# A change to a kernel

A Trainium2 kernel in raw Bass. Each change is traced through the code before it is run; then its result is given, and at the end why.

## The inputs

From the reference program:

~~~python
kernel_name = 'mk_dlrm_tower_d1_rec_r8_2b36f3'
~~~

The reference program's inputs, by name, type and shape:

~~~text
dense_ctx: float32 [2048, 16]
ids: int32 [2048, 16]
tbl_0: float32 [1250, 256]
tbl_1: float32 [12500, 256]
tbl_2: float32 [1000, 256]
tbl_3: float32 [12500, 256]
tbl_4: float32 [1250, 256]
tbl_5: float32 [1250, 256]
tbl_6: float32 [12500, 256]
tbl_7: float32 [12500, 256]
tbl_8: float32 [1000, 256]
tbl_9: float32 [12500, 256]
tbl_10: float32 [1250, 256]
tbl_11: float32 [12500, 256]
tbl_12: float32 [1250, 256]
tbl_13: float32 [12500, 256]
tbl_14: float32 [1000, 256]
tbl_15: float32 [1000, 256]
W_top1: float32 [64, 512]
b_top1: float32 [512]
W_top2: float32 [512, 256]
b_top2: float32 [256]
W_top3: float32 [256, 1]
L0_rec_Ws: float32 [3, 16, 256]
L0_rec_bs: float32 [3, 16]
~~~

## The kernel

This version passes the check below.

~~~python
from contextlib import ExitStack
import numpy as np
import concourse.bass as bass
from concourse import mybir
FP32 = mybir.dt.float32
INT32 = mybir.dt.int32
UINT32 = mybir.dt.uint32
ALU = mybir.AluOpType
ACT = mybir.ActivationFunctionType
AX = mybir.AxisListType
VOCABS = [1250, 12500, 1000, 12500, 1250, 1250, 12500, 12500, 1000, 12500, 1250, 12500, 1250, 12500, 1000, 1000]
P = 128
BATCH = 2048
F = 16
E = 256
LAYERS = 3
EC = E // P
ROWS = P // F
TILES = BATCH // ROWS
QUAD = 4
QUADS = TILES // QUAD
GROUP = 16
SLOTS = GROUP // QUAD
GROUPS = TILES // GROUP
BLOCKS = QUAD * EC * ROWS
WRAP = F + F // 2
SHIFTS = F // 2
PAIRS = SHIFTS * F + F // 2
PAIR_TILES = 2
HALVES = QUAD // PAIR_TILES
LAG1 = SLOTS + 3
LAG2 = 3 * SLOTS + 1
DENSE = 16
HID1, HID2 = 512, 256
CHUNK = 512
CHUNKS = BATCH // CHUNK
CHUNK_TILES = TILES // CHUNKS
H1 = HID1 // P
H2 = HID2 // P
PER_TILE = EC * ROWS
DVE_BLOCKS = (BLOCKS, BLOCKS, BLOCKS, BLOCKS - PER_TILE // 2)
POOL_SLOTS = [j for j in range(SLOTS) if DVE_BLOCKS[j] < BLOCKS]
RELUS0 = QUAD + 1
def at_least(eng, sem, value):
    if not isinstance(value, int) or value > 0:
        eng.wait_ge(sem, value)
def exists(n, count):
    return not isinstance(n, int) or 0 <= n < count
def build(nc, tables, ids_t, id_top, id_base, w_cols, biases, ident, block_ones, own_field,
          unpack_sel, dense_t, w_top1, b_top1, w_top2, b_top2, w_top3, y_out):
    ctx = ExitStack()
    with ctx:
        def sb(name, shape, dt=FP32):
            return ctx.enter_context(nc.sbuf_tensor(name, shape, dt))
        def ps(name, shape):
            return ctx.enter_context(nc.psum_tensor(name, shape, FP32))
        def sem(name):
            return ctx.enter_context(nc.semaphore(name))
        emb = sb("emb", [P, SLOTS, QUAD * E])
        emb_t = sb("emb_t", [P, SLOTS, BLOCKS * WRAP])
        prods = sb("prods", [P, 2, QUAD, EC * ROWS * PAIRS])
        relu0 = sb("relu0", [P, QUAD, PAIRS - F])
        own0 = sb("own0", [P, GROUP, F])
        own_sum0 = sb("own_sum0", [P, GROUP])
        proj = sb("proj", [P, TILES, 2, F])
        outer = sb("outer", [P, 2, 2, QUAD, F * F])
        z_all = sb("z_all", [P, LAYERS, TILES])
        z_diag = sb("z_diag", [P, 2, GROUP * F])
        z_rep = sb("z_rep", [P, 2, GROUP * F])
        ids_sb = sb("ids_sb", [P, TILES], INT32)
        rows_sb = sb("rows_sb", [P, TILES], INT32)
        rows_now = sb("rows_now", [P, GROUP], UINT32)
        id_lim = sb("id_lim", [P, 2], INT32)
        id_lim_f = sb("id_lim_f", [P, 2])
        w_sb = sb("w_sb", [P, LAYERS, EC, 2, 2 * F])
        bias_sb = sb("bias_sb", [P, LAYERS])
        ident_sb = sb("ident_sb", [P, P])
        ones_sb = sb("ones_sb", [P, P])
        own_sb = sb("own_sb", [P, F])
        unpack_sb = sb("unpack_sb", [P, LAYERS, ROWS, LAYERS * F])
        h0 = sb("h0", [LAYERS * F + DENSE, BATCH])
        w1_sb = sb("w1_sb", [LAYERS * F + DENSE, HID1])
        b1_sb = sb("b1_sb", [P, H1])
        w2_sb = sb("w2_sb", [P, H1, HID2])
        b2_sb = sb("b2_sb", [P, H2])
        w3_sb = sb("w3_sb", [P, H2])
        y_sb = sb("y_sb", [1, 2, CHUNK])
        h1 = sb("h1", [P, H1, CHUNK])
        h2 = sb("h2", [P, H2, CHUNK])
        turn_ps = ps("turn_ps", [P, 2, QUAD * E])
        sum_ps = ps("sum_ps", [P, HALVES, 512])
        proj_ps = ps("proj_ps", [P, 512])
        rep_ps = ps("rep_ps", [P, 512])
        ids_in = sem("ids_in")
        consts_in = sem("consts_in")
        top_in = sem("top_in")
        dve_setup = sem("dve_setup")
        rows_ready = sem("rows_ready")
        rows_copied = sem("rows_copied")
        gathered = [sem(f"gathered{j}") for j in range(SLOTS)]
        turned = sem("turned")
        emb_t_ready = sem("emb_t_ready")
        prods_dve = sem("prods_dve")
        prods_pool = sem("prods_pool")
        sums_done = sem("sums_done")
        relu0_ready = sem("relu0_ready")
        own_sum_ready = sem("own_sum_ready")
        proj_done = sem("proj_done")
        proj_ready = sem("proj_ready")
        z0_ready = sem("z0_ready")
        z_ready = [None, sem("z_ready1"), sem("z_ready2")]
        diag_ready = [sem(f"diag_ready{k}") for k in range(2)]
        rep_done = [sem(f"rep_done{k}") for k in range(2)]
        rep_ready = [sem(f"rep_ready{k}") for k in range(2)]
        outer_ready = [sem(f"outer_ready{k}") for k in range(2)]
        unpacked = sem("unpacked")
        h0_ready = sem("h0_ready")
        h1_done = sem("h1_done")
        h1_ready = sem("h1_ready")
        h2_done = sem("h2_done")
        h2_ready = sem("h2_ready")
        y_done = sem("y_done")
        y_ready = sem("y_ready")
        y_stored = sem("y_stored")
        N_CONSTS = 6
        N_TOP = 6
        LAST = GROUPS + 4
        def made(g, j):
            return 2 * (g * SLOTS + j + 1)
        def made_pool(g, j):
            return 2 * (g * len(POOL_SLOTS) + len([s for s in POOL_SLOTS if s <= j]))
        def before(g, j, by):
            return g + (j - by) // SLOTS, (j - by) % SLOTS
        def multiply(eng, j, b0, b1, own, done):
            x = emb_t[:, j, :].rearrange("p (n w) -> p n w", w=WRAP)[:, b0:b1, :]
            out = prods[:, j % 2, :, :].rearrange("p t (n k) -> p (t n) k", k=PAIRS)[:, b0:b1, :]
            step = [list(d) for d in x.ap]
            shifted = bass.AP(x.tensor, x.offset, [step[0], step[1], [1, SHIFTS], [1, F]])
            same = own[:, b0:b1, :]
            every = same[:, :, 0:F].rearrange("p n (u f) -> p n u f", u=1).broadcast_to([P, b1 - b0, SHIFTS, F])
            eng.tensor_tensor(out[:, :, 0:SHIFTS * F].rearrange("p n (s f) -> p n s f", f=F), every, shifted,
                              ALU.mult).then_inc(done, 1)
            eng.tensor_tensor(out[:, :, SHIFTS * F:], same[:, :, 0:F // 2], x[:, :, F // 2:F], ALU.mult).then_inc(done, 1)
        def quad_waits(eng, g, j):
            eng.wait_ge(emb_t_ready, 2 * (g * SLOTS + j + 1))
            at_least(eng, sums_done, HALVES * (g * SLOTS + j - 1))
        def outer_products(eng, k, g, j):
            if exists(g, GROUPS):
                q = g * SLOTS + j
                eng.wait_ge(rep_ready[k], g + 1)
                at_least(eng, z_ready[k + 1], QUAD * (q - 1))
                y = proj[:, bass.ds(q * QUAD, QUAD), k, :]
                y = y.rearrange("p t (f u) -> p t f u", u=1).broadcast_to([P, QUAD, F, F])
                z = z_rep[:, k, j * QUAD * F:(j + 1) * QUAD * F].rearrange("p (t u f) -> p t u f", u=1, f=F)
                z = z.broadcast_to([P, QUAD, F, F])
                out = outer[:, k, j % 2, :, :].rearrange("p t (f g) -> p t f g", g=F)
                eng.tensor_tensor(out, y, z, ALU.mult).then_inc(outer_ready[k], 1)
        def spread(eng, k, g):
            if exists(g, GROUPS):
                if k == 0:
                    eng.wait_ge(z0_ready, g + 1)
                else:
                    eng.wait_ge(z_ready[1], (g + 1) * GROUP)
                at_least(eng, rep_ready[k], g)
                z = z_all[:, k, bass.ds(g * GROUP, GROUP)].rearrange("p (t u) -> p t u", u=1).broadcast_to([P, GROUP, F])
                m = own_sb[:].rearrange("p (u f) -> p u f", u=1).broadcast_to([P, GROUP, F])
                eng.tensor_tensor(z_diag[:, k, :].rearrange("p (t f) -> p t f", f=F), z, m, ALU.mult).then_inc(diag_ready[k], 1)
        block = ctx.enter_context(nc.Block())
        @block.sync
        def _(sp):
            sp.dma_start(ids_sb[:], ids_t).then_inc(ids_in, 16)
            sp.dma_start(id_lim[:, 0:1], id_top).then_inc(ids_in, 16)
            sp.dma_start(id_lim[:, 1:2], id_base).then_inc(ids_in, 16)
            sp.dma_start(ident_sb[:], ident).then_inc(consts_in, 16)
            sp.dma_start(w_sb[:], w_cols).then_inc(consts_in, 16)
            sp.dma_start(bias_sb[:], biases).then_inc(consts_in, 16)
            sp.dma_start(ones_sb[:], block_ones).then_inc(consts_in, 16)
            sp.dma_start(own_sb[:], own_field).then_inc(consts_in, 16)
            sp.dma_start(unpack_sb[:], unpack_sel).then_inc(consts_in, 16)
            sp.dma_start(h0[LAYERS * F:, :], dense_t).then_inc(top_in, 16)
            sp.dma_start(w1_sb[:], w_top1).then_inc(top_in, 16)
            sp.dma_start(b1_sb[:], b_top1).then_inc(top_in, 16)
            sp.dma_start(w2_sb[:], w_top2).then_inc(top_in, 16)
            sp.dma_start(b2_sb[:], b_top2).then_inc(top_in, 16)
            sp.dma_start(w3_sb[:], w_top3).then_inc(top_in, 16)
            for c in range(CHUNKS):
                sp.wait_ge(y_ready, c + 1)
                sp.dma_start(y_out[:, c * CHUNK:(c + 1) * CHUNK], y_sb[:, c % 2, :]).then_inc(y_stored, 16)
                sp.wait_ge(y_stored, 16 * (c + 1))
        @block.gpsimd
        def _(pool):
            pool.wait_ge(rows_ready, 1)
            def take_rows(g, j):
                if exists(g, GROUPS):
                    q = g * SLOTS + j
                    at_least(pool, turned, q - SLOTS + 1)
                    at_least(pool, gathered[j], g * QUAD * 16)
                    nc.gpsimd.tensor_copy(rows_now[:, j * QUAD:(j + 1) * QUAD],
                                          rows_sb[:, bass.ds(q * QUAD, QUAD)].bitcast(UINT32)).then_inc(rows_copied, 1)
            def rows_taken(g, j):
                if exists(g, GROUPS):
                    pool.wait_ge(rows_copied, g * SLOTS + j + 1)
            def gather(g, j):
                if exists(g, GROUPS):
                    for i in range(QUAD):
                        nc.gpsimd.indirect_dma_start(
                            out=emb[:, j, i * E:(i + 1) * E], out_offset=None, in_=tables,
                            in_offset=bass.IndirectOffsetOnAxis(ap=rows_now[:, j * QUAD + i:j * QUAD + i + 1], axis=0),
                        ).then_inc(gathered[j], 16)
            def products(g, j):
                if exists(g, GROUPS) and j in POOL_SLOTS:
                    quad_waits(pool, g, j)
                    multiply(nc.gpsimd, j, DVE_BLOCKS[j], BLOCKS, emb_t[:, j, :].rearrange("p (n w) -> p n w", w=WRAP), prods_pool)
            def step(g):
                for j in range(SLOTS):
                    g3, j3 = before(g, j, -3)
                    take_rows(g3, j3)
                    rows_taken(g3, j3)
                    g1, j1 = before(g, j, -1)
                    products(g1, j1)
                    outer_products(nc.gpsimd, 0, *before(g, j, LAG1))
                    gather(g3, j3)
                    outer_products(nc.gpsimd, 1, *before(g, j, LAG2))
            for j in range(3):
                take_rows(0, j)
            rows_taken(0, 2)
            for j in range(3):
                gather(0, j)
            pool.wait_ge(consts_in, N_CONSTS * 16)
            products(0, 0)
            for g in range(4):
                step(g)
            with pool.Fori(4, GROUPS - 1) as g:
                step(g)
            for g in range(GROUPS - 1, LAST):
                step(g)
        @block.vector
        def _(dve):
            dve.wait_ge(ids_in, 3 * 16)
            nc.vector.tensor_copy(id_lim_f[:], id_lim[:]).then_inc(dve_setup, 1)
            dve.wait_ge(dve_setup, 1)
            nc.vector.tensor_scalar(rows_sb[:], ids_sb[:], 0.0, id_lim_f[:, 0:1], ALU.max, ALU.min).then_inc(dve_setup, 1)
            dve.wait_ge(dve_setup, 2)
            nc.vector.tensor_scalar(rows_sb[:], rows_sb[:], id_lim_f[:, 1:2], None, ALU.add).then_inc(rows_ready, 1)
            dve.wait_ge(consts_in, N_CONSTS * 16)
            def finish0(g):
                if exists(g, GROUPS):
                    dve.wait_ge(relu0_ready, RELUS0 * SLOTS * (g + 1))
                    nc.vector.tensor_reduce(own_sum0[:], own0[:], AX.X, ALU.add).then_inc(own_sum_ready, 1)
                    dve.wait_ge(own_sum_ready, g + 1)
                    z = z_all[:, 0, bass.ds(g * GROUP, GROUP)]
                    nc.vector.scalar_tensor_tensor(out=z, in0=z, scalar=2.0, in1=own_sum0[:],
                                                   op0=ALU.mult, op1=ALU.add).then_inc(z0_ready, 1)
            def products(g, j):
                if exists(g, GROUPS):
                    quad_waits(dve, g, j)
                    multiply(nc.vector, j, 0, DVE_BLOCKS[j], turn_ps[:, j % 2, :].rearrange("p (n f) -> p n f", f=F), prods_dve)
            def step(g):
                for j in range(SLOTS):
                    products(*before(g, j, -1))
                    if j == 0:
                        spread(nc.vector, 1, g - 3)
                        finish0(g - 1)
                    if j == 1:
                        spread(nc.vector, 0, g - 1)
            products(0, 0)
            for g in range(4):
                step(g)
            with dve.Fori(4, GROUPS - 1) as g:
                step(g)
            for g in range(GROUPS - 1, LAST):
                step(g)
        @block.scalar
        def _(act):
            act.wait_ge(consts_in, N_CONSTS * 16)
            def take_turned(g, j):
                if exists(g, GROUPS):
                    q = g * SLOTS + j
                    act.wait_ge(turned, q + 1)
                    at_least(act, prods_dve, made(g - 1, j))
                    if j in POOL_SLOTS:
                        at_least(act, prods_pool, made_pool(g - 1, j))
                    at_least(act, proj_done, g)
                    src = turn_ps[:, j % 2, :].rearrange("p (n f) -> p n f", f=F)
                    out = emb_t[:, j, :].rearrange("p (n w) -> p n w", w=WRAP)
                    nc.scalar.copy(out[:, :, 0:F], src).then_inc(emb_t_ready, 1)
                    nc.scalar.copy(out[:, :, F:WRAP], src[:, :, 0:F // 2]).then_inc(emb_t_ready, 1)
            def take_proj(g):
                if exists(g, GROUPS):
                    act.wait_ge(proj_done, g + 1)
                    nc.scalar.copy(proj[:, bass.ds(g * GROUP, GROUP), :, :],
                                   proj_ps[:].rearrange("p (k t f) -> p t k f", k=2, f=F)).then_inc(proj_ready, 1)
            def relu_pairs(g, j):
                if exists(g, GROUPS):
                    q = g * SLOTS + j
                    for i in range(QUAD):
                        h, t = i // PAIR_TILES, i % PAIR_TILES
                        act.wait_ge(sums_done, HALVES * q + h + 1)
                        nc.scalar.activation(relu0[:, i, :], sum_ps[:, h, t * PAIRS + F:(t + 1) * PAIRS], ACT.Relu,
                                             bias=bias_sb[:, 0:1], accum_out=z_all[:, 0, bass.ds(q * QUAD + i, 1)]).then_inc(relu0_ready, 1)
                    at_least(act, own_sum_ready, g)
                    own = sum_ps[:, :, 0:PAIR_TILES * PAIRS].rearrange("p h (t k) -> p h t k", k=PAIRS)[:, :, :, 0:F]
                    nc.scalar.activation(own0[:, j * QUAD:(j + 1) * QUAD, :].rearrange("p (h t) f -> p h t f", h=HALVES), own,
                                         ACT.Relu, bias=bias_sb[:, 0:1]).then_inc(relu0_ready, 1)
            def relu_outer(k, g, j):
                if exists(g, GROUPS):
                    q = g * SLOTS + j
                    act.wait_ge(outer_ready[k], q + 1)
                    for i in range(QUAD):
                        x = outer[:, k, j % 2, i, :]
                        nc.scalar.activation(x, x, ACT.Relu, bias=bias_sb[:, k + 1:k + 2],
                                             accum_out=z_all[:, k + 1, bass.ds(q * QUAD + i, 1)]).then_inc(z_ready[k + 1], 1)
            def take_rep(k, g):
                if exists(g, GROUPS):
                    act.wait_ge(rep_done[k], g + 1)
                    at_least(act, outer_ready[k], g * SLOTS)
                    nc.scalar.copy(z_rep[:, k, :], rep_ps[:, 0:GROUP * F]).then_inc(rep_ready[k], 1)
            def step(g):
                for j in range(SLOTS):
                    relu_pairs(*before(g, j, 1))
                    take_turned(*before(g, j, -2))
                    if j == 3:
                        take_rep(0, g - 1)
                    if j == 1:
                        take_rep(1, g - 3)
                    relu_outer(0, *before(g, j, LAG1 + 1))
                    relu_outer(1, *before(g, j, LAG2 + 1))
                    if j == 2:
                        take_proj(g)
            take_turned(0, 0)
            take_turned(0, 1)
            for g in range(4):
                step(g)
            with act.Fori(4, GROUPS - 1) as g:
                step(g)
            for g in range(GROUPS - 1, LAST):
                step(g)
            act.wait_ge(top_in, N_TOP * 16)
            for c in range(CHUNKS):
                act.wait_ge(unpacked, c + 1)
                nc.scalar.copy(h0[0:LAYERS * F, c * CHUNK:(c + 1) * CHUNK], rep_ps[0:LAYERS * F, :]).then_inc(h0_ready, 1)
                for i in range(H1):
                    act.wait_ge(h1_done, c * H1 + i + 1)
                    if c > 0:
                        act.wait_ge(h2_done, c * H2)
                    nc.scalar.activation(h1[:, i, :], turn_ps[:, i // 2, i % 2 * 512:(i % 2 + 1) * 512], ACT.Relu,
                                         bias=b1_sb[:, i:i + 1]).then_inc(h1_ready, 1)
                for i in range(H2):
                    act.wait_ge(h2_done, c * H2 + i + 1)
                    if c > 0:
                        act.wait_ge(y_done, c)
                    nc.scalar.activation(h2[:, i, :], sum_ps[:, i, :], ACT.Relu, bias=b2_sb[:, i:i + 1]).then_inc(h2_ready, 1)
                act.wait_ge(y_done, c + 1)
                if c >= 2:
                    act.wait_ge(y_stored, 16 * (c - 1))
                nc.scalar.copy(y_sb[:, c % 2, :], proj_ps[0:1, :]).then_inc(y_ready, 1)
        @block.tensor
        def _(pe):
            pe.wait_ge(consts_in, N_CONSTS * 16)
            def turn(g, j):
                if exists(g, GROUPS):
                    q = g * SLOTS + j
                    pe.wait_ge(gathered[j], (g + 1) * QUAD * 16)
                    at_least(pe, emb_t_ready, 2 * (q - 1))
                    at_least(pe, prods_dve, made(*before(g, j, 2)))
                    for i in range(QUAD * EC):
                        last = nc.tensor.transpose(turn_ps[:, j % 2, i * P:(i + 1) * P], emb[:, j, i * P:(i + 1) * P], ident_sb[:])
                    last.then_inc(turned, 1)
            def sum_pairs(g, j):
                if exists(g, GROUPS):
                    q = g * SLOTS + j
                    pe.wait_ge(prods_dve, made(g, j))
                    if j in POOL_SLOTS:
                        pe.wait_ge(prods_pool, made_pool(g, j))
                    for h in range(HALVES):
                        at_least(pe, relu0_ready, RELUS0 * q)
                        x = prods[:, j % 2, h * PAIR_TILES:(h + 1) * PAIR_TILES, :]
                        x = x.rearrange("p t (c r k) -> p c r t k", c=EC, r=ROWS)
                        for c in range(EC):
                            for odd in range(2):
                                for s in range(ROWS // 2):
                                    last = nc.tensor.matmul(
                                        sum_ps[s * 2 * F:(s + 1) * 2 * F, h, 0:PAIR_TILES * PAIRS], w_sb[:, 0, c, odd, :],
                                        x[:, c, 2 * s + odd, :, :], start=c == 0 and odd == 0, stop=c == EC - 1 and odd == 1)
                        last.then_inc(sums_done, 1)
            def project(g):
                if exists(g, GROUPS):
                    pe.wait_ge(emb_t_ready, 2 * SLOTS * (g + 1))
                    at_least(pe, proj_ready, g)
                    x = emb_t[:].rearrange("p q (t c r w) -> p c r (q t) w", t=QUAD, c=EC, r=ROWS)
                    for k in range(2):
                        for c in range(EC):
                            for odd in range(2):
                                for s in range(ROWS // 2):
                                    last = nc.tensor.matmul(
                                        proj_ps[s * 2 * F:(s + 1) * 2 * F, k * GROUP * F:(k + 1) * GROUP * F],
                                        w_sb[:, k + 1, c, odd, :], x[:, c, 2 * s + odd, :, 0:F],
                                        start=c == 0 and odd == 0, stop=c == EC - 1 and odd == 1)
                    last.then_inc(proj_done, 1)
            def repeat_z(k, g):
                if exists(g, GROUPS):
                    pe.wait_ge(diag_ready[k], g + 1)
                    if k == 0:
                        at_least(pe, rep_ready[1], g - 1)
                    else:
                        pe.wait_ge(rep_ready[0], min(g + 2, GROUPS) if isinstance(g, int) else g + 2)
                    nc.tensor.matmul(rep_ps[:, 0:GROUP * F], ones_sb[:], z_diag[:, k, :], start=True, stop=True).then_inc(rep_done[k], 1)
            def step(g):
                for j in range(SLOTS):
                    turn(*before(g, j, -2))
                    if j == 1:
                        repeat_z(1, g - 3)
                    if j == 2:
                        repeat_z(0, g - 1)
                    sum_pairs(g, j)
                    if j == 1:
                        project(g)
            turn(0, 0)
            turn(0, 1)
            for g in range(4):
                step(g)
            with pe.Fori(4, GROUPS - 1) as g:
                step(g)
            for g in range(GROUPS - 1, LAST):
                step(g)
            pe.wait_ge(top_in, N_TOP * 16)
            pe.wait_ge(z_ready[2], TILES)
            pe.wait_ge(rep_ready[1], GROUPS)
            for c in range(CHUNKS):
                if c > 0:
                    pe.wait_ge(h0_ready, c)
                for r in range(ROWS):
                    for k in range(LAYERS):
                        last = nc.tensor.matmul(rep_ps[0:LAYERS * F, r * CHUNK_TILES:(r + 1) * CHUNK_TILES], unpack_sb[:, k, r, :],
                                                z_all[:, k, c * CHUNK_TILES:(c + 1) * CHUNK_TILES], start=k == 0, stop=k == LAYERS - 1)
                last.then_inc(unpacked, 1)
                pe.wait_ge(h0_ready, c + 1)
                for i in range(H1):
                    if c > 0:
                        pe.wait_ge(h1_ready, (c - 1) * H1 + i + 1)
                    nc.tensor.matmul(turn_ps[:, i // 2, i % 2 * 512:(i % 2 + 1) * 512], w1_sb[:, i * P:(i + 1) * P],
                                     h0[:, c * CHUNK:(c + 1) * CHUNK], start=True, stop=True).then_inc(h1_done, 1)
                for i in range(H2):
                    if c > 0:
                        pe.wait_ge(h2_ready, (c - 1) * H2 + i + 1)
                    for a in range(H1):
                        pe.wait_ge(h1_ready, c * H1 + a + 1)
                        last = nc.tensor.matmul(sum_ps[:, i, :], w2_sb[:, a, i * P:(i + 1) * P], h1[:, a, :],
                                                start=a == 0, stop=a == H1 - 1)
                    last.then_inc(h2_done, 1)
                if c > 0:
                    pe.wait_ge(y_ready, c)
                for i in range(H2):
                    pe.wait_ge(h2_ready, c * H2 + i + 1)
                    last = nc.tensor.matmul(proj_ps[0:1, :], w3_sb[:, i:i + 1], h2[:, i, :], start=i == 0, stop=i == H2 - 1)
                last.then_inc(y_done, 1)
def shape_constants():
    row_of = np.arange(P) // F
    unpack = np.zeros((ROWS, F, LAYERS, ROWS, LAYERS, F), np.float32)
    for r in range(ROWS):
        for k in range(LAYERS):
            unpack[r, range(F), k, r, k, range(F)] = 1.0
    return dict(
        id_top=np.tile(np.array(VOCABS, np.int32) - 1, ROWS).reshape(P, 1),
        id_base=np.tile(np.cumsum([0] + VOCABS[:-1]).astype(np.int32), ROWS).reshape(P, 1),
        ident=np.eye(P, dtype=np.float32), block_ones=(row_of[:, None] == row_of[None, :]).astype(np.float32),
        own_field=np.tile(np.eye(F, dtype=np.float32), (ROWS, 1)),
        unpack_sel=unpack.reshape(P, LAYERS, ROWS, LAYERS * F))
def kernel(**inputs):
    import concourse.bacc as bacc
    from concourse.bass_utils import run_bass_kernel_spmd
    x = {name: np.asarray(a) for name, a in inputs.items()}
    ids = x["ids"].reshape(ROWS, TILES, F).transpose(0, 2, 1).reshape(P, TILES)
    w = x["L0_rec_Ws"].reshape(LAYERS, F, EC, P).transpose(3, 0, 2, 1)
    w_cols = np.zeros((P, LAYERS, EC, 2, 2 * F), w.dtype)
    w_cols[:, :, :, 0, :F] = w
    w_cols[:, :, :, 1, F:] = w
    dense = x["dense_ctx"].reshape(ROWS, CHUNKS, CHUNK_TILES, DENSE).transpose(3, 1, 0, 2).reshape(DENSE, BATCH)
    const = shape_constants()
    arrays = {
        "tables": np.concatenate([x[f"tbl_{i}"] for i in range(F)], axis=0),
        "ids_t": ids, "id_top": const["id_top"], "id_base": const["id_base"],
        "w_cols": w_cols, "biases": np.tile(x["L0_rec_bs"].T, (ROWS, 1)),
        "ident": const["ident"], "block_ones": const["block_ones"], "own_field": const["own_field"],
        "unpack_sel": const["unpack_sel"], "dense_t": dense,
        "w_top1": x["W_top1"], "b_top1": x["b_top1"].reshape(H1, P).T,
        "w_top2": x["W_top2"].reshape(H1, P, HID2).transpose(1, 0, 2), "b_top2": x["b_top2"].reshape(H2, P).T,
        "w_top3": x["W_top3"].reshape(H2, P).T,
    }
    arrays = {name: np.ascontiguousarray(a) for name, a in arrays.items()}
    nc = bacc.Bacc("TRN2", target_bir_lowering=False, num_devices=1)
    args = [nc.dram_tensor(name, a.shape, mybir.dt.from_np(a.dtype), kind="ExternalInput").ap() for name, a in arrays.items()]
    y = nc.dram_tensor("y", (1, BATCH), FP32, kind="ExternalOutput").ap()
    build(nc, *args, y)
    r = run_bass_kernel_spmd(nc, [arrays], core_ids=[0])
    got = r.results[0]["y"].reshape(CHUNKS, ROWS, CHUNK_TILES)
    return got.transpose(1, 0, 2).reshape(BATCH, 1)
~~~

## The check

Each version is built for the chip and then run in the instruction-level simulator with its race detector on. The run must end, and the outputs must be finite and agree with the reference within bounds. A version can fail by a data race, a semaphore race, a deadlock, NaN or inf, wrong values, a read of memory that it has not written, or a refusal by the build. The simulator fills memory that was never written with NaN and refuses most reads of bytes that still belong to an earlier tile.

## Change 1, to the kernel above

~~~diff
--- before.py
+++ after.py
@@ -101,6 +101,7 @@
         turned = sem("turned")
         emb_t_ready = sem("emb_t_ready")
         prods_dve = sem("prods_dve")
+        squares_ready = sem("squares_ready")
         prods_pool = sem("prods_pool")
         sums_done = sem("sums_done")
         relu0_ready = sem("relu0_ready")
@@ -135,10 +136,10 @@
             x = emb_t[:, j, :].rearrange("p (n w) -> p n w", w=WRAP)[:, b0:b1, :]
             out = prods[:, j % 2, :, :].rearrange("p t (n k) -> p (t n) k", k=PAIRS)[:, b0:b1, :]
             step = [list(d) for d in x.ap]
-            shifted = bass.AP(x.tensor, x.offset, [step[0], step[1], [1, SHIFTS], [1, F]])
+            shifted = bass.AP(x.tensor, x.offset + 1, [step[0], step[1], [1, SHIFTS - 1], [1, F]])
             same = own[:, b0:b1, :]
-            every = same[:, :, 0:F].rearrange("p n (u f) -> p n u f", u=1).broadcast_to([P, b1 - b0, SHIFTS, F])
-            eng.tensor_tensor(out[:, :, 0:SHIFTS * F].rearrange("p n (s f) -> p n s f", f=F), every, shifted,
+            every = same[:, :, 0:F].rearrange("p n (u f) -> p n u f", u=1).broadcast_to([P, b1 - b0, SHIFTS - 1, F])
+            eng.tensor_tensor(out[:, :, F:SHIFTS * F].rearrange("p n (s f) -> p n s f", f=F), every, shifted,
                               ALU.mult).then_inc(done, 1)
             eng.tensor_tensor(out[:, :, SHIFTS * F:], same[:, :, 0:F // 2], x[:, :, F // 2:F], ALU.mult).then_inc(done, 1)
         def quad_waits(eng, g, j):
@@ -285,6 +286,13 @@
                     out = emb_t[:, j, :].rearrange("p (n w) -> p n w", w=WRAP)
                     nc.scalar.copy(out[:, :, 0:F], src).then_inc(emb_t_ready, 1)
                     nc.scalar.copy(out[:, :, F:WRAP], src[:, :, 0:F // 2]).then_inc(emb_t_ready, 1)
+            def squares(g, j):
+                if exists(g, GROUPS):
+                    q = g * SLOTS + j
+                    act.wait_ge(emb_t_ready, 2 * (q + 1))
+                    at_least(act, sums_done, HALVES * (q - 1))
+                    out = prods[:, j % 2, :, :].rearrange("p t (n k) -> p (t n) k", k=PAIRS)[:, :, 0:F]
+                    nc.scalar.square(out, emb_t[:, j, :].rearrange("p (n w) -> p n w", w=WRAP)[:, :, 0:F]).then_inc(squares_ready, 1)
             def take_proj(g):
                 if exists(g, GROUPS):
                     act.wait_ge(proj_done, g + 1)
@@ -319,6 +327,7 @@
                 for j in range(SLOTS):
                     relu_pairs(*before(g, j, 1))
                     take_turned(*before(g, j, -2))
+                    squares(*before(g, j, -1))
                     if j == 3:
                         take_rep(0, g - 1)
                     if j == 1:
@@ -329,6 +338,7 @@
                         take_proj(g)
             take_turned(0, 0)
             take_turned(0, 1)
+            squares(0, 0)
             for g in range(4):
                 step(g)
             with act.Fori(4, GROUPS - 1) as g:
@@ -369,6 +379,7 @@
             def sum_pairs(g, j):
                 if exists(g, GROUPS):
                     q = g * SLOTS + j
+                    pe.wait_ge(squares_ready, q + 1)
                     pe.wait_ge(prods_dve, made(g, j))
                     if j in POOL_SLOTS:
                         pe.wait_ge(prods_pool, made_pool(g, j))
~~~

### Trace

1. Hunks in order.
 - A semaphore `squares_ready` is added.
 - In `multiply`, `shifted` starts at `x.offset + 1` with 7 shifts, `every` is broadcast to 7 shifts, and the output is columns `F:SHIFTS * F` of each product block in `prods`.
 - A ScalarE function `squares(g, j)` reads `emb_t[:, j]` columns 0:F and writes `prods[:, j % 2]` columns 0:F. It waits on `emb_t_ready` and `sums_done`, and increments `squares_ready`.
 - `squares(*before(g, j, -1))` enters the ScalarE step after `take_turned`, and `squares(0, 0)` enters the prologue.
 - `sum_pairs` on TensorE gains `pe.wait_ge(squares_ready, q + 1)`.

2. Shapes in `multiply`. F = 16, WRAP = 24, SHIFTS = 8, PAIRS = 136, BLOCKS = 4*2*8 = 64. The shifted view reads element 1 + s + f with s 0..6 and f 0..15, so indices 1 to 22, inside the 24-wide block. The output slice 16:128 is 112 wide, which is 7*16. Output row s of the new slice holds x[f]*x[f+s+1], which is old row s+1 at old column (s+1)*16 + f. The second instruction still fills 128:136. Columns 0:16 are now left to `squares` alone.

3. Are columns 0:16 filled for all blocks? `squares` takes `"p t (n k) -> p (t n) k"` with `[:, :, 0:F]`, which gives [128, 64, 16]. Its input is [128, 64, 16] from `emb_t`. That covers both VectorE's blocks and the tail 60..63 that GpSimd multiplies at j = 3 (PER_TILE = 16, so DVE_BLOCKS[3] = 56 and the tail is in fact 56..63, correcting the figure just given). The old row 0 was x[f] times x[f], so the square is the same value. `emb_t` is an exact fp32 copy of `turn_ps`, so the source change alters nothing.

4. Operand legality. Both operands of `nc.scalar.square` are SBUF fp32 with three dimensions, and dim 0 is the partition. The Trainium skill's "ScalarE: Activation LUTs" lists `Square` as an activation function with a budget of 1 ULP, so precision is no issue. That the builder offers a `square` shorthand is not shown in the printed lines; the function itself is available on this engine. No PSUM is touched, so no bank conflict is added. Space does not grow.

5. Read after write of `emb_t` on ScalarE. Writers are the two copies in `take_turned`, each `.then_inc(emb_t_ready, 1)`. `squares` for quad q waits for 2*(q+1). Prologue: takes for quads 0 and 1 are issued, then `squares(0, 0)` waits for 2, the two increments of quad 0. Step 0 takes quad 2 and squares quad 1, waiting for 4. At g = 5, j = 3 it squares (6, 0), q = 24, waiting for 50, and quad 25 has been issued just before by `take_turned`. Only ScalarE increments this semaphore, in queue order, so the wait means what it says.

6. Does the write of `prods` meet the older reader? Slot j % 2 was last read by `sum_pairs` of quad q-2. That quad's second half brings `sums_done` to 2*(q-1), and the line `at_least(act, sums_done, HALVES * (q - 1))` waits for exactly this. For q = 0 and 1 the value is 0 or less in a Python integer and is skipped, with no earlier reader. q = 2 waits for 2. In the dynamic loop q is at least 17, so the value is positive.

7. Against the other writers of `prods`: VectorE and GpSimd write columns 16:136 of the blocks, ScalarE columns 0:16. In bytes, each 544-byte block splits at byte 64, and nothing overlaps. The accesses interleave but share no byte, so no order is needed among them.

8. Reader of the squares. `sum_pairs(g, j)` waits for `squares_ready` q+1, then for the product semaphores, before its first matmul. `squares_ready` gets one increment per quad, by ScalarE alone. Quad 0 needs 1, quad 63 needs 64. The last square is quad 63, issued at g = 15, j = 2; at g = 15, j = 3 the call is (16, 0), which `exists` drops. In the loop g reaches 14, whose j = 3 gives group 15, valid. Hence 64 increments meet 64 waits.

9. Can the next write to `emb_t[:, j]` overtake the square's read? `take_turned` of quad q+4 is the writer, on the same queue. It does not wait on `squares_ready` directly. It does wait for `turned` q+5, raised by `turn(q+4)`, which TensorE issues in step q+2, after `sum_pairs(q)` and `sum_pairs(q+1)` in its program. The sequencer of TensorE had to pass the `squares_ready` wait of q+1, a value only reached when the square of quad q had completed. So the chain square, `squares_ready`, TensorE, `turned`, ScalarE holds without relying on queue order.

10. Write after write by squares of q and q+2 in one slot: `sums_done` 2*(q+1) follows `sum_pairs(q)`, which followed `squares_ready` q+1. The same chain closes it.

11. Deadlock. In ScalarE step q the new call handles q+1 and waits for `sums_done` 2q. The first call of that same step, `relu_pairs` of q-1, has already waited for HALVES*(q-1)+2 = 2q. Its `emb_t_ready` wait asks only for work already issued. Neither wait adds blocking on another engine.

12. On TensorE, `sum_pairs(q)` now needs the square from ScalarE step q-1. It already needed `relu0_ready` of 5*q, whose last increment comes from `relu_pairs(q-1)` in ScalarE step q, later in that queue. The new requirement is therefore implied by an older one, for q at least 1. For q = 0 the square sits in the prologue behind the takes of quads 0 and 1, needing `turned` 2. TensorE issues turns 0, 1 and then 2 before `sum_pairs(0, 0)`. Turn 1 waits on nothing from the squares, and turn 2 waits for `emb_t_ready` 2 and `prods_dve` 2, both produced from quad 0. No cycle forms.

13. Waits moved from the old products: `made` still counts two VectorE increments per quad, since `multiply` keeps two instructions. `made_pool` likewise. The `turn_ps` reuse guard `prods_dve` still covers VectorE's reads, and `squares` does not read `turn_ps`. `project` only reads `emb_t`, and two readers do not conflict. `relu_pairs` reads `own` from columns 0:F of the sums, still the projected squares.

14. Weighing. Every product column has one writer, all counts match, and no new wait can close a cycle. The riskiest new access is the ScalarE write into `prods`, closed before it by `at_least(act, sums_done, HALVES * (q - 1))` and after it by `pe.wait_ge(squares_ready, q + 1)`. What remains is the unseen shorthand `nc.scalar.square`. The forecast is a pass.

Verdict before the run: it passes the check (chance of passing: 90 in 100).

### Result

The version passed the check.

## Why change 1 passed

A near version failed with a data race:

~~~text
PsumBankConflict: PSUM bank conflict (core 0): Activation READ(turn_ps) and the earlier DVE READ(turn_ps) both use PSUM bank 0, partitions 0-31, and nothing orders them: the earlier instruction is DVE instruction #5 and engine Activation is only synchronized with DVE instructions through #3.
Prior Instruction I-809 : DVE TensorTensor out=[dt.float32@prods_set+128:[[17408, 128], [136, 64], [1, 8]]] in=[dt.float32@turn_ps_set:[[2048, 128], [16, 64], [1, 8]], dt.float32@emb_t_set+8:[[6144, 128], [24, 64], [1, 8]]] op=AluOpType.mult  update:S[prods_dve]++1
[cut]
~~~

From that version to this one:

~~~diff
--- before.py
+++ after.py
@@ -290,7 +290,8 @@
                 if exists(g, GROUPS):
                     q = g * SLOTS + j
+                    act.wait_ge(emb_t_ready, 2 * (q + 1))
                     at_least(act, sums_done, HALVES * (q - 1))
                     out = prods[:, j % 2, :, :].rearrange("p t (n k) -> p (t n) k", k=PAIRS)[:, :, 0:F]
-                    nc.scalar.square(out, turn_ps[:, j % 2, :].rearrange("p (n f) -> p n f", f=F)).then_inc(squares_ready, 1)
+                    nc.scalar.square(out, emb_t[:, j, :].rearrange("p (n w) -> p n w", w=WRAP)[:, :, 0:F]).then_inc(squares_ready, 1)
             def take_proj(g):
                 if exists(g, GROUPS):
@@ -373,5 +374,4 @@
                     at_least(pe, emb_t_ready, 2 * (q - 1))
                     at_least(pe, prods_dve, made(*before(g, j, 2)))
-                    at_least(pe, squares_ready, q - 1)
                     for i in range(QUAD * EC):
                         last = nc.tensor.transpose(turn_ps[:, j % 2, i * P:(i + 1) * P], emb[:, j, i * P:(i + 1) * P], ident_sb[:])
~~~

The easiest place to break was the source of the new square. ScalarE issues `squares` while VectorE may still be in `multiply`, whose `own` operand is `turn_ps[:, j % 2, :]`. This version reads `emb_t[:, j, :]` in SBUF after `act.wait_ge(emb_t_ready, 2 * (q + 1))`, so the square touches no PSUM bank.

The near version squared `turn_ps` itself. Its message names an Activation read and DVE instruction #5, a read of bank 0 at partitions 0-31, with Activation synchronized only through DVE #3. After the three setup instructions, #5 is the second multiply of quad 0. The Activation side is likely `squares(0, 0)`.

Two unordered reads of one bank and quadrant by two engines count as a conflict. That rule comes from the message and from the Trainium skill's PSUM page, which measured ScalarE-read with VectorE-read raising `PSUM_COLLISION`. The near version on a chip is not run.

The ScalarE copies in `take_turned` also read `turn_ps`, but are kept apart. VectorE's products of a quad wait for both copies through `emb_t_ready`. The next use of the slot waits for `turned`, which follows the `prods_dve` wait in `turn`.

The other new access, the write to `prods` columns 0:16, is held by `sums_done` before and `squares_ready` after.

The trace in hindsight. The forecast was right. Step 4 ("No PSUM is touched, so no bank conflict is added") and step 13 ("`squares` does not read `turn_ps`") close the risk that broke the near version. Step 14 ranks the `prods` write as riskiest instead; steps 6 and 8 close that. Step 3 corrects its own tail to 56..63, which recounts as 64 - 8 = 56. The counts of steps 8, 9 and 12 hold: 64 increments, `turned` q+5, `relu0_ready` 5*q. Step 4 rested on a guess that the builder offers `nc.scalar.square`; the pass settles it.

To carry over. When work moves to ScalarE beside a VectorE instruction that reads PSUM, check whether the moved instruction reads the same bank: two unordered reads conflict there, so take the operand from an SBUF copy whose completion is waited on.
